# A change to a kernel

A Trainium2 kernel in raw Bass. Each change is traced through the code before it is run; then its result is given, and at the end why.

## The inputs

The reference program's inputs, by name, type and shape:

~~~text
x: float32 [2, 256, 128]
ctx_1024: float32 [2, 512, 128]
mask_BxS2_bf1: bool [2, 512]
mask_BxS2_bk0: bool [2, 512]
L0_attn_Wq: float32 [128, 128]
L0_attn_Aq: float32 [128, 8]
L0_attn_Bq: float32 [8, 128]
L0_attn_Wk: float32 [128, 128]
L0_attn_Ak: float32 [128, 8]
L0_attn_Bk: float32 [8, 128]
L0_attn_Wv: float32 [128, 128]
L0_attn_Av: float32 [128, 8]
L0_attn_Bv: float32 [8, 128]
L0_attn_Wp: float32 [128, 128]
L0_xattn_ln1_s: float32 [128]
L0_xattn_ln1_b: float32 [128]
L0_xattn_lnc_s: float32 [128]
L0_xattn_lnc_b: float32 [128]
L0_xattn_Wq: float32 [128, 1024]
L0_xattn_Wkv: float32 [128, 2048]
L0_xattn_null_kv: float32 [2, 64]
L0_xattn_Wo: float32 [1024, 128]
L0_xattn_lno_s: float32 [128]
L0_xattn_lno_b: float32 [128]
L0_ffn_gate_w: float32 [8, 128]
L0_ffn_balance_bias: float32 [8]
L0_ffn_w1: float32 [8, 256, 128]
L0_ffn_w2: float32 [8, 128, 256]
L1_attn_Wq: float32 [128, 128]
L1_attn_bq: float32 [128]
L1_attn_Wk: float32 [128, 128]
L1_attn_bk: float32 [128]
L1_attn_Wv: float32 [128, 128]
L1_attn_bv: float32 [128]
L1_attn_Wo: float32 [128, 128]
L1_attn_bo: float32 [128]
L1_xattn_Wq: float32 [128, 128]
L1_xattn_bq: float32 [128]
L1_xattn_Wk: float32 [128, 128]
L1_xattn_bk: float32 [128]
L1_xattn_Wv: float32 [128, 128]
L1_xattn_bv: float32 [128]
L1_xattn_Wo: float32 [128, 128]
L1_xattn_bo: float32 [128]
L1_ffn_gate_w: float32 [64, 128]
L1_ffn_gate_b: float32 [64]
L1_ffn_w1: float32 [64, 88, 128]
L1_ffn_w2: float32 [64, 128, 88]
L1_ffn_w3: float32 [64, 88, 128]
L1_ffn_ws1: float32 [176, 128]
L1_ffn_ws2: float32 [128, 176]
L1_ffn_ws3: float32 [176, 128]
~~~

## The kernel

This version passes the check below. Parts that the changes do not touch are left out, as marked.

~~~python
from contextlib import ExitStack
import numpy as np
import concourse.bass as bass
from concourse import mybir
P = 128
B, T, S2 = 2, 256, 512
N = B * T
NT = N // P
H = 16
DH = P // H
XC = 8
XD = 64
E0, F0, K0 = 8, 256, 2
E1, F1, K1, CAP = 64, 88, 6, 64
# ... lines 15 to 22 left out
F32, F16, BF16, U8 = mybir.dt.float32, mybir.dt.float16, mybir.dt.bfloat16, mybir.dt.uint8
ALU = mybir.AluOpType
ACT = mybir.ActivationFunctionType
AX = mybir.AxisListType.X
ds = bass.ds
# ... lines 28 to 34 stand in the diff
    p = np.arange(P)
    c = np.zeros((P, C_ALL), np.float32)
    c[:, C_ID:C_ID + P] = np.eye(P)
    c[:, C_KM:C_KM + 4] = p[:, None] % 32 // DH == np.arange(4)
    slope = np.float32(2.0 ** -0.5 * (2.0 ** -0.5) ** np.arange(H))
    heads = [8 * (i // 4) + i % 4 + 4 * k for i in range(PAIRS_A) for k in range(2)]
    c[:, C_SL:C_SL + 2 * H] = np.repeat(slope[heads], 2)
    c[:, C_QS] = -np.float32(DH ** -0.5) / slope[p // DH]
    j = np.arange(P)
    near = np.where(j[None] <= p[:, None], j[None] - p[:, None], 1e34)
    c[:, C_REL:C_REL + BLK] = np.concatenate([near, j[None] - p[:, None] - P, near], 1)
    c[:, C_SUM:C_SUM + P] = p[:, None] == p[None] // 64 * 64 + 32 + np.where(p[None] % 64 < 32, p[None] % 32 // DH, 0)
# ... lines 47 to 53 stand in the diff
    g[:, G_ID:G_ID + P] = np.eye(P)
    g[:, G_SLOT:G_SLOT + E1 * CAP] = np.arange(E1 * CAP)[None] // E1 + 1
    return c, g
def decoder(nc, x, ctx, mask_x0, mask_x1, consts, halfs, cols, rows, gate_rows, lora, w_a0, w_x0, wq_t_x0, wo_x0, null_kv,
            gate0, w_e0, w_a1, w_x1, w_out, gate1, w13_e1, w2_e1, ws13, ws2, out):
    with ExitStack() as stack:
        def sb(name, shape, dt=F32):
            return stack.enter_context(nc.sbuf_tensor(name, shape, dt))
        def sem(name):
            return stack.enter_context(nc.semaphore(name))
        ps = stack.enter_context(nc.psum_tensor("ps", [P, 8, 512], F32))
        PT_BANK, O_BANK, Y_BANK = 4, 6, 7
        cs = sb("cs", [P, C_ALL])
        hs = sb("hs", [P, G_ALL], F16)
        vec = sb("vec", [P, len(COLS)])
        row = sb("row", [P, len(ROWS), P])
        grow = sb("grow", [P, E0 + E1])
        ident = cs[:, C_ID:C_ID + P]
        ident16 = hs[:, G_ID:G_ID + P]
# ... lines 73 to 77 left out
        WRING = 4
# ... lines 79 to 82 left out
        g1w = sb("g1w", [P, E1])
# ... lines 84 to 86 left out
        RING = 4
        w13r = sb("w13r", [P, RING, 4, F1])
        w2r = sb("w2r", [F1, RING, 2, P])
        mask_words = sb("mask_words", [P, 2, B, S2 // 4], mybir.dt.uint32)
        maskb = mask_words[:].bitcast(U8)
        X = sb("X", [P, NT, P])
        XB = sb("XB", [P, NT, P])
        R = sb("R", [P, NT, P])
# ... lines 95 to 101 stand in the diff
        QT = sb("QT", [P, N])
        OT = sb("OT", [P, N])
        VM = sb("VM", [P, 4, 8, 4, VW])
        region = sb("region", [P, 8192])
        def part_of(buffer, first, **sizes):
            names = " ".join(sizes)
            width = int(np.prod(list(sizes.values())))
            return buffer[:, first:first + width].rearrange(f"p ({names}) -> p {names}", **sizes)
# ... lines 110 to 125 left out
        zh = sb("zh", [P, P], F16)
        region2 = sb("region2", [P, 5120])
        KM = part_of(region2, 3072, r=4, c=N)
        KX = part_of(region2, 0, r=4, c=N)
# ... lines 130 to 133 left out
        TR = tuple(part_of(region, 4104 + 1024 * i, t=4, q=T) if i < HR - 1 else part_of(region2, 4096, t=4, q=T)
                   for i in range(HR))
        KC = part_of(region2, 0, i=2, s=S2)
        QC = part_of(region2, 1024, i=2, q=T)
        VC = part_of(region2, 1536, i=3, t=4, d=P)
        OC = sb("OC", [P, XC, T])
        OC_late = (part_of(CN[:].rearrange("p t d -> p (t d)"), 0, c=4, q=T), part_of(region2, 3072, c=4, q=T))
# ... lines 141 to 150 left out
        PNT = sb("PNT", [H, N])
# ... lines 152 to 175 left out
        EX = part_of(CNf, 0, t=NT, e=E1)
        SC = part_of(CNf, 256, t=NT, e=E1)
        SB = part_of(CNf, 512, t=NT, e=E1 + 2)
        T8 = sb("T8", [P, NT, 8])
        MARK = 1e38
        RP = sb("RP", [P, NT, E1 + 2])
        SEL = part_of(npf, 256, t=NT, e=E1)
        SELh = sb("SELh", [P, NT, E1], F16)
        WT = part_of(npf, 512, t=NT, e=E1)
        XH = sb("XH", [P, NT, P], F16)
        XL = sb("XL", [P, NT, P], F16)
        QS = sb("QS", [P, NT, E1], F16)
        PH = region[:].bitcast(F16).rearrange("p (t s e) -> p t s e", t=NT, s=CAP)
        XBT = part_of(region2, 0, e=E1, s=CAP)
        e0f = e0w[:].rearrange("p e k f -> p (e k f)")
        ZG = part_of(e0f[0:F1, :], 0, k=2, n=N)
        ZH = part_of(e0f[0:F1, :], 1024, k=2, n=N)
# ... lines 193 to 199 stand in the diff
            small = sem("load_small")
            late = sem("load_late")
            x = sem("load_x")
            consts = sem("load_consts")
            halfs = sem("load_halfs")
            lora = sem("load_lora")
            w_a0 = sem("load_w_a0")
            ctx = sem("load_ctx")
# ... lines 208 to 246 left out
        ring_full = tuple(sem(f"weights_in_{r}") for r in range(4))
        X0_FULL = 16 * 2 * XC // WRING
# ... lines 249 to 302 left out
        A0_STEPS = tuple(range(16)) + 3 * (None,)
        L1_STEPS = tuple(range(16, 32)) + 2 * (None,) + tuple(range(32, 48)) + 3 * (None,)
        def run_pairs(eng, pair, ahead=0):
            for t in range(RING):
                pair(t, t)
            with eng.Fori(1, PAIRS // RING - ahead) as i:
                for r in range(RING):
                    pair(RING * i + r, r)
            for t in range(PAIRS - RING * ahead, PAIRS + 2):
                pair(t, t % RING)
        def known(t):
            return isinstance(t, int)
# ... lines 315 to 325 left out
        class e1:
# ... lines 327 to 332 left out
            queue = sem("e1_queue")
            parts = sem("e1_parts")
            onehot = sem("e1_onehot")
            gather_ps = sem("e1_gather_ps")
            gather_act = sem("e1_gather_act")
# ... lines 338 to 345 stand in the diff
            hg = sem("e1_hg")
            y = sem("e1_y")
            ys = sem("e1_ys")
            added = sem("e1_added")
        PAIRS = E1 // 2
        block = stack.enter_context(nc.Block())
        @block.sync
        def _(sp):
            sp.dma_start(lora_sb[:], lora).then_inc(ld.lora, 16)
            sp.dma_start(X[:], x.rearrange("(t p) d -> p t d", p=P)).then_inc(ld.x, 16)
            sp.dma_start(cs[:, 0:C_NH], consts[:, 0:C_NH]).then_inc(ld.consts, 16)
            sp.dma_start(wa0[:], w_a0).then_inc(ld.w_a0, 16)
            sp.dma_start(hs[:, 0:G_SLOT], halfs[:, 0:G_SLOT]).then_inc(ld.halfs, 16)
            sp.dma_start(nkv[:], null_kv).then_inc(ld.small, 16)
            sp.dma_start(cs[:, C_NH:], consts[:, C_NH:]).then_inc(ld.small, 16)
            sp.dma_start(wqt, wq_t_x0).then_inc(ld.wo_all, 16)
            sp.dma_start(wo_all[:], wo_x0).then_inc(ld.wo_all, 16)
            sp.dma_start(vec[:], cols).then_inc(ld.small, 16)
            sp.dma_start(row[:], rows.broadcast_to([P, len(ROWS), P])).then_inc(ld.small, 16)
            sp.dma_start(grow[:], gate_rows.broadcast_to([P, E0 + E1])).then_inc(ld.small, 16)
            sp.dma_start(mask_words[:, 0], mask_x0.broadcast_to([P, B, S2 // 4])).then_inc(ld.small, 16)
            sp.dma_start(mask_words[:, 1], mask_x1.broadcast_to([P, B, S2 // 4])).then_inc(ld.small, 16)
            sp.dma_start(wout[:], w_out).then_inc(ld.late, 16)
            sp.dma_start(g0w[:], gate0).then_inc(ld.late, 16)
            sp.dma_start(wa1[:], w_a1).then_inc(ld.late, 16)
            sp.dma_start(wx1[:], w_x1).then_inc(ld.late, 16)
            sp.dma_start(g1w[:], gate1).then_inc(ld.late, 16)
            sp.dma_start(ws13_sb[:], ws13).then_inc(ld.late, 16)
            sp.dma_start(ws2_sb[:], ws2).then_inc(ld.late, 16)
            sp.dma_start(hs[:, G_SLOT:], halfs[:, G_SLOT:]).then_inc(ld.late, 16)
            for u in range(WRING):
                sp.dma_start(x0ring[:, u], w_x0[u]).then_inc(ring_full[u], 16)
            sp.dma_start(e0w[:], w_e0).then_inc(ld.late, 16)
            for u in range(WRING, UNITS):
# ... lines 380 to 396 stand in the diff
                sp.dma_start(tiles_out[:, 2 * half:2 * half + 2], X[:, 2 * half:2 * half + 2]).then_inc(stored, 16)
            sp.wait_ge(stored, 32)
        @block.gpsimd
        def _(pool):
            nc.gpsimd.memset(zh[:], 0.0).then_inc(const_ready, 1)
# ... lines 402 to 418 left out
            def based(b, n, which):
# ... lines 420 to 422 left out
                nc.gpsimd.tensor_tensor(XB[:, tiles], X[:, tiles],
                                        base[:, which, :].unsqueeze(1).broadcast_to([P, 2, P]),
# ... lines 425 to 436 left out
            for v in range(2 * UNITS):
# ... lines 438 to 445 left out
                if v < 2 * UNITS - 2:
                    for q in range(2):
                        last = nc.gpsimd.tensor_scalar(SR[:, v % HR, q, 0:S2], SR[:, v % HR, q, 0:S2], XI[:, v % HR, q:q + 1],
                                                       None, ALU.mult)
                    last.then_inc(x0.probs, 1)
                nc.gpsimd.tensor_tensor(PNN[:, 2 * b:2 * b + 2, h:h + 1], SR[:, v % HR, :, S2:SW],
                                        XI[:, v % HR, :].unsqueeze(2), ALU.mult).then_inc(x0.null_p, 1)
# ... lines 453 to 459 left out
                if v == 4:
                    pool.wait_ge(ln_done, normed(nm.A0_1))
                    pool.wait_ge(ld.small, SMALL)
                    nc.gpsimd.tensor_tensor(XB[:], X[:], row[:, 1, :].unsqueeze(1).broadcast_to([P, NT, P]),
# ... lines 464 to 485 left out
        def _(pe):
            def turn(k, n=None, bank=Y_BANK, tiles=range(NT), first=0):
                for i, t in enumerate(tiles):
                    if n is not None:
                        pe.wait_ge(ln_done, normed(n, i + 1))
                    last = nc.tensor.transpose(ps[:, bank, first + i * P:first + (i + 1) * P], k[:, t, :], ident)
                last.then_inc(turned, 1)
            def score(g):
                stage, (b, pair, r), bank = stage_of(g), place_of(g), 2 * (g % 2)
# ... lines 495 to 502 left out
                if stage == A1:
                    for c in range(T // W):
                        for k in range(2):
                            rows = slice(64 * pair + 32 * k, 64 * pair + 32 * k + 32)
                            if c:
                                shown = keys[rows, r, b * T + W * (c - 1):b * T + W * (c + 1)]
                            else:
                                shown = keys[rows, r, b * T:b * T + W].unsqueeze(1).broadcast_to([32, 2, W])
                            last = nc.tensor.matmul(
                                ps[W * (c % 2):W * (c % 2) + W, bank + k, (c // 2) * P:(c // 2 + 1) * P],
                                QT[rows, b * T + c * W:b * T + (c + 1) * W], shown, start=True, stop=True)
                            if c == T // W - 1:
                                last.then_inc(att.scores, 1)
                else:
                    for q in range(2):
                        for k in range(2):
                            rows = slice(64 * pair + 32 * k, 64 * pair + 32 * k + 32)
                            last = nc.tensor.matmul(ps[:, bank + k, q * P:q * P + (q + 1) * P],
                                                    QT[rows, b * T + q * P:b * T + (q + 1) * P],
                                                    keys[rows, r, b * T:b * T + (q + 1) * P], start=True, stop=True)
                            if q == 1:
                                last.then_inc(att.scores, 1)
            def flip(g):
                for k in range(2):
# ... lines 527 to 529 left out
                    for j in range(2 if stage_of(g) == A1 else 3):
                        last = nc.tensor.transpose(ps[:, PT_BANK + k, j * P:(j + 1) * P],
                                                   SRA[:, g % RING_A, k, j * P:(j + 1) * P], ident)
                    last.then_inc(att.flipped, 1)
            def attend(g):
                stage, j, (b, pair, r) = stage_of(g), seq_of(g), place_of(g)
# ... lines 536 to 545 left out
                for c in range(T // W if stage == A1 else 2):
                    for k in range(2):
# ... lines 548 to 552 left out
                        last = nc.tensor.matmul(
                            ps[64 * k:64 * k + VW, O_BANK, pair * T + span.start:pair * T + span.stop],
                            v[:, 2 * pair + k, :], PTA[:, g % RING_A, k, probs],
# ... lines 556 to 566 left out
            def sums(j):
                pe.wait_ge(att.heads_out, j + 1)
                for i in range(4):
                    last = nc.tensor.transpose(ps[:, Y_BANK, i * P:(i + 1) * P], OS[:, i // 2, i % 2 * P:(i % 2 + 1) * P],
                                               ident)
                last.then_inc(att.sums, 1)
            def spread(j):
                pe.wait_ge(att.inverse, 2 * j + 2)
                for i in range(4):
                    last = nc.tensor.transpose(ps[:, Y_BANK, i * P:(i + 1) * P],
                                               RX[:, i, :], ident)
# ... lines 578 to 628 left out
            def project_q(u, bank=J_BANK, first=0):
                b = u // XC
                pe.wait_ge(ring_full[u % WRING], 16 * (u // WRING + 1))
                nc.tensor.matmul(ps[:, bank, first:first + T], x0ring[:, u % WRING, 0, :], XT[:, b * T:(b + 1) * T],
                                 start=True, stop=True).then_inc(x0.q_ps, 1)
            def project_k(u, bank=J_BANK):
                b = u // XC
                pe.wait_ge(ring_full[u % WRING], 16 * (u // WRING + 1))
# ... lines 637 to 644 left out
            def x0_score(u):
                pe.wait_ge(x0.q, u + 1)
                pe.wait_ge(x0.k, u + 1)
                for q in range(2):
                    for k in range(2):
                        if u and q == 0:
                            pe.wait_ge(x0.neg, 2 * u - 1 + k)
                        rows = slice(XD * k, XD * k + XD)
                        nc.tensor.matmul(ps[:, S_BANK + 2 * k + q, :], QC[rows, u % 2, q * P:(q + 1) * P],
                                         KC[rows, u % 2, :], start=True, stop=True).then_inc(x0.scores, 1)
# ... lines 655 to 810 left out
            def shared_keys():
                for t in range(NT):
                    last = nc.tensor.transpose(ps[:, PT_BANK, t * P:(t + 1) * P], C[:, 4 * (t // 2) + t % 2, :], ident)
                last.then_inc(turned, 1)
                for b in range(B):
                    for t in range(4):
                        last = nc.tensor.matmul(ps[:, PT_BANK + 1, b:b + 1], C[:, 4 * b + t, :], mean_col[:],
                                                start=(t == 0), stop=(t == 3))
                last.then_inc(x1m.mean_ps, 1)
            def window_queries(b):
# ... lines 821 to 824 left out
                nc.tensor.matmul(ps[:, Y_BANK if b else PT_BANK, 0:T], wa1[:, 0, :], part,
# ... lines 826 to 851 left out
            nc.tensor.matmul(ps[:, PT_BANK + 1, B:2 * B], wx1[:, 2, :], MC[:], start=True, stop=True).then_inc(x1m.value_ps, 1)
# ... lines 853 to 858 left out
            for k in range(3):
                value = MVB[:, k - 1:k] if k else vec[:, 6:7]
                last = nc.tensor.matmul(ps[:, PT_BANK, k * P:(k + 1) * P], value.broadcast_to([P, P]),
# ... lines 862 to 953 left out
            for t in range(NT):
                last = nc.tensor.matmul(ps[:, 4, t * E1:(t + 1) * E1], XT[:, t * P:(t + 1) * P], g1w[:],
# ... lines 956 to 961 left out
            pe.wait_ge(e1.sel, SEL_DONE)
            for t in range(NT):
                for j in range(t + 1):
                    g = G_CUM if j == t else G_ONE
# ... lines 966 to 971 stand in the diff
                    nc.tensor.matmul(ps[:, O_BANK, t * P:(t + 1) * P], ZH[:, k, t * P:(t + 1) * P], ws2_sb[:, k, :],
                                     start=(t == 0 and k == 0), stop=False, skip_group_check=True)
            pe.wait_ge(e1.parts, 2)
            for g in range(8):
                for t in range(NT):
                    if t == 0:
                        pe.wait_ge(e1.onehot, g + 1)
                    if t == 0 and g >= 4:
                        pe.wait_ge(e1.gather_act, g - 3)
                    for part in (XH, XL):
                        last = nc.tensor.matmul(ps[:, g % 4, :], part[:, t, :],
                                                PH[:, t, 8 * g:8 * g + 8, :].rearrange("p s e -> p (s e)"),
                                                start=(t == 0 and part is XH), stop=(t == NT - 1 and part is XL))
                last.then_inc(e1.gather_ps, 1)
            pe.wait_ge(e1.gather_act, 8)
# ... lines 987 to 1001 stand in the diff
                                                start=True, stop=True)
                    last.then_inc(e1.hidden, 1)
                if not known(t) or 1 <= t < PAIRS + 1:
                    q, rr = 1 - p, (r - 1) % RING
                    pe.wait_ge(e1.hg, t)
                    if not known(t) or t >= 3:
                        pe.wait_ge(e1.ys, t - 2)
                    for k in range(2):
                        last = nc.tensor.matmul(ps[k * CAP:(k + 1) * CAP, 4 + q, 0:P], HG[:, q, k * CAP:(k + 1) * CAP],
                                                w2r[:, rr, k, :], start=True, stop=True)
# ... lines 1012 to 1017 stand in the diff
                    last.then_inc(e1.added, 1)
# ... lines 1019 to 1025 stand in the diff
                if stage == A1:
                    act.wait_ge(att.neg, g + 1)
                    act.wait_ge(att.flipped, 2 * (g - RING_A) + 2)
                else:
                    act.wait_ge(att.peak, g + 1 - (16 if stage == X1 else 0))
                for k in range(2):
                    scale = -(2.0 ** (-(8 * pair + 4 * k + r + 1) / 2)) if stage == A0 else -1.0
# ... lines 1033 to 1038 left out
            def flip_out(g):
# ... lines 1040 to 1042 left out
                for k in range(2):
                    act.wait_ge(att.flipped, 2 * g + k + 1)
                    nc.scalar.copy(PTA[:, g % RING_A, k, 0:w], ps[:, PT_BANK + k, 0:w]).then_inc(att.flip_act, 1)
# ... lines 1046 to 1052 left out
            def heads_out(j):
                act.wait_ge(att.heads, PAIRS_A * (j + 1))
                nc.scalar.copy(OS[:].rearrange("p s q -> p (s q)"), ps[:, O_BANK, :]).then_inc(att.heads_out, 1)
            def values(j, src):
# ... lines 1057 to 1062 left out
                else:
                    act.wait_ge(const_ready, 3)
                    first = VM[:, 0, 4 * b + (1 if stage == A0 else 0), 0, 0:1].offset
                    cells = bass.AP(VM, first, [[VM_ROW, P], [VM_ROW // 4 + DH, 4], [VW, n], [1, DH]])
                nc.scalar.copy(cells, src.rearrange("p (w r d) -> p r w d", r=4, d=DH)).then_inc(att.vm, 1)
            def queries(j, src):
# ... lines 1069 to 1071 left out
                if stage == A0:
                    ins = nc.scalar.mul(part, src, cs[:, C_QS:C_QS + 1])
# ... lines 1074 to 1077 left out
            def turn_out(n, dst, src):
                act.wait_ge(turned, n)
                nc.scalar.copy(dst, src).then_inc(turned_out, 1)
# ... lines 1081 to 1084 left out
            def null_scores(b, bank, first):
                act.wait_ge(x0.sn_ps, b + 1)
                nc.scalar.mul(SN[:, 2 * b:2 * b + 2], ps[:, bank, first:first + 2 * H].rearrange("p (t h) -> p t h", t=2),
                              -H ** -0.5).then_inc(x0.sn, 1)
            def q_out(u, bank=6, first=0):
                act.wait_ge(x0.q_ps, u + 1)
                nc.scalar.mul(QC[:, u % 2, :], ps[:, bank, first:first + T], -H ** -0.5).then_inc(x0.q, 1)
            def k_out(u, bank=6):
                act.wait_ge(x0.k_ps, u + 1)
                nc.scalar.copy(KC[:, u % 2, :], ps[:, bank, :]).then_inc(x0.k, 1)
# ... lines 1095 to 1101 left out
            def v_out(u, bank=6):
                act.wait_ge(x0.v_ps, u + 1)
                nc.scalar.copy(VC[:, u % 3].rearrange("p t d -> p (t d)"), ps[:, bank, :]).then_inc(x0.v, 1)
            def x0_flip_out(v):
                act.wait_ge(x0.flipped, 2 * v + 2)
                if v >= HR:
                    act.wait_ge(x0.heads, v // 2 - 1)
                nc.scalar.copy(TR[v % HR][:, 2:4, :].rearrange("p t q -> p (t q)"), ps[:, 5, :]).then_inc(x0.flip_act, 1)
            turn_out(1, XT[:], ps[:, Y_BANK, :])
            queries(0, ps[:, PT_BANK, 0:T])
            values(0, ps[:, Y_BANK, 0:T])
            def between_a0(t):
                if t == 1:
                    act.wait_ge(x0.nvo_ps, 1)
                    nc.scalar.copy(nvo[:], ps[0:H, Y_BANK, 0:P])
                    nc.scalar.copy(WN[:], ps[:, Y_BANK, P:P + H]).then_inc(x0.nvo, 1)
# ... lines 1118 to 1121 left out
                if t == 7 or t == 9:
# ... lines 1123 to 1125 left out
                    nc.scalar.activation(CNT[:, k * S2:(k + 1) * S2], ps[:, Y_BANK, :], ACT.Identity, bias=vec[:, 3:4],
# ... lines 1127 to 1141 left out
            for u in range(UNITS):
# ... lines 1143 to 1148 left out
                if u == 10:
                    act.wait_ge(x0.pnt_ps, 1)
                    nc.scalar.copy(PNT[:, 0:T], ps[0:H, 6, T:2 * T]).then_inc(x0.pnt, 1)
                if u == 15:
                    turn_out(6, XT[:, 0:T], ps[:, 6, 0:T])
                if u >= 1:
                    x0_flip_out(2 * u - 2)
# ... lines 1156 to 1159 left out
                if u >= 1:
                    x0_flip_out(2 * u - 1)
                if u + 1 < UNITS:
                    v_out(u + 1)
                if u == 10:
                    act.wait_ge(x0.out, 1)
                    nc.scalar.copy(XN[:, 0:2, :].rearrange("p t d -> p (t d)"), ps[:, 6, 0:T]).then_inc(x0.out_copied, 1)
# ... lines 1167 to 1176 left out
            x0_flip_out(2 * UNITS - 2)
            silu(1)
            x0_flip_out(2 * UNITS - 1)
            act.wait_ge(x0.pnt_ps, 2)
            nc.scalar.copy(PNT[:, T:2 * T], ps[0:H, 6, 0:T]).then_inc(x0.pnt, 1)
            silu(2)
            silu(3)
            turn_out(7, CT[:], ps[:, PT_BANK, :])
            act.wait_ge(x1m.mean_ps, 1)
            nc.scalar.copy(MC[:], ps[:, PT_BANK + 1, 0:B]).then_inc(x1m.mean, 1)
# ... lines 1187 to 1190 left out
            for n in range(E0, 2 * E0):
# ... lines 1192 to 1195 left out
                if n == E0 + 5:
                    queries(2, ps[:, PT_BANK, 0:T])
# ... lines 1198 to 1225 left out
            attention(L1_STEPS, between_l1)
            heads_out(5)
            turn_out(14, XT[:, T:2 * T], ps[:, Y_BANK, 0:T])
            act.wait_ge(e1.low, 1)
            for t in range(NT):
# ... lines 1231 to 1236 stand in the diff
                act.wait_ge(e1.gather_ps, g + 1)
                nc.scalar.copy(XBT[:, :, 8 * g:8 * g + 8].rearrange("p e s -> p s e"),
                               ps[:, g % 4, :].rearrange("p (s e) -> p s e", s=8)).then_inc(e1.gather_act, 1)
# ... lines 1240 to 1249 stand in the diff
                    nc.scalar.activation(GG[:, p, :], ps[0:F1, 2 + p, 0:2 * CAP], ACT.Silu).then_inc(e1.silu, 1)
                if not known(t) or 1 <= t < PAIRS + 1:
                    q = 1 - p
                    act.wait_ge(e1.y, t)
                    if not known(t) or t >= 3:
                        act.wait_ge(e1.added, t - 2)
                    nc.scalar.copy(YS[:, q, :], ps[:, 4 + q, 0:P]).then_inc(e1.ys, 1)
            run_pairs(act, pair)
        @block.vector
        def _(dve):
# ... lines 1260 to 1272 left out
            def norm_apply(n, src, dst):
                dve.wait_ge(ln_rstd, n + 1)
                for t in range(NORM_TILES[n]):
                    nc.vector.tensor_scalar(dst[:, t, :], src[:, t, :], mv[:, t, 0:1], rstd[:, t:t + 1],
                                            ALU.subtract, ALU.mult).then_inc(ln_done, 1)
# ... lines 1278 to 1280 left out
            def lows(g):
# ... lines 1282 to 1290 left out
                terms = negrel[:, b, :] if stage == X1 else cs[:, C_REL:C_REL + BLK]
# ... lines 1292 to 1301 left out
                if stage == A0:
                    i = g % PAIRS_A
                    nc.vector.tensor_tensor(NM[:, slot, :], MN[:, slot, :], cs[:, C_SL + 4 * i:C_SL + 4 * i + 4],
                                            ALU.mult).then_inc(att.peak, 1)
# ... lines 1306 to 1313 left out
            def inverted(j):
# ... lines 1315 to 1318 left out
                for u in range(2):
                    last = nc.vector.tensor_copy(
                        RX.rearrange("p s (k u c) -> p (s k) u c", k=2, u=2)[:, :, u, :].rearrange("p s (r d) -> p s r d", d=DH),
                        RZ[:].rearrange("p s k r -> p (s k) r").unsqueeze(3).broadcast_to([P, 8, 4, DH]))
                last.then_inc(att.inverse, 1)
            def divided(j):
                dve.wait_ge(att.spread, j + 1)
                nc.vector.tensor_tensor(OT[:], OS[:].rearrange("p s q -> p (s q)"), ps[:, Y_BANK, :],
                                        ALU.mult).then_inc(att.divided, 1)
# ... lines 1328 to 1337 left out
            def keys(j, src, bias):
                stage, b = j // B, j % B
                dve.wait_ge(att.k_ps, j + 1)
                for r in range(4):
                    dst, mask = (KX if stage == X1 else KM)[:, r, b * T:(b + 1) * T], cs[:, C_KM + r:C_KM + r + 1]
                    if bias is None:
                        nc.vector.tensor_scalar(dst, src, mask, None, ALU.mult).then_inc(att.km, 1)
                    else:
                        nc.vector.tensor_scalar(dst, src, bias, mask, ALU.add, ALU.mult).then_inc(att.km, 1)
            dve.wait_ge(weff_ps, 1)
            dve.wait_ge(ld.w_a0, 16)
            nc.vector.scalar_tensor_tensor(wa0[:], ps[:, 0, 0:3 * P].rearrange("p (k d) -> p k d", k=3), 2.0,
                                           wa0[:], ALU.mult, ALU.add).then_inc(weff, 1)
            dve.wait_ge(ld.consts, 16)
            keys(0, ps[:, O_BANK, 0:T], None)
            def between_a0(t):
                if t == 0:
                    dve.wait_ge(ld.small, SMALL)
                    nc.vector.tensor_scalar(nk2[:], cs[:, C_HALF:C_HALF + 2], nkv[:, 0:1], None, ALU.mult)
                    nc.vector.tensor_scalar(nv16[:].rearrange("p c h -> p (c h)"), cs[:, C_NH:C_NH + XC * H], nkv[:, 1:2],
                                            None, ALU.mult).then_inc(x0.null_w, 1)
                if t == 1:
                    dve.wait_ge(ld.ctx, 16)
                    norm_stats(nm.CN0, C[:, 0:4], EPS_X)
                if t == 2:
                    norm_apply(nm.CN0, C[:, 0:4], CN[:, 0:4])
# ... lines 1364 to 1366 left out
                if t == 5:
                    norm_stats(nm.CN1, C[:, 4:8], EPS_X)
                if t == 6:
                    norm_apply(nm.CN1, C[:, 4:8], CN[:, 4:8])
                if t == 8:
                    nc.vector.tensor_scalar(negpad[:], maskb[:, 0], -BIG, BIG, ALU.mult, ALU.add).then_inc(x0.negpad, 1)
# ... lines 1373 to 1399 left out
            def inverse(v):
# ... lines 1401 to 1404 left out
                if v >= 2 * UNITS - 2:
                    dve.wait_ge(x0.inverse, v + 1)
                    for q in range(2):
                        last = nc.vector.tensor_scalar(SR[:, v % HR, q, 0:S2], SR[:, v % HR, q, 0:S2], XI[:, v % HR, q:q + 1],
                                                       None, ALU.mult)
                    last.then_inc(x0.last_probs, 1)
            def x0_flip_out(v):
                dve.wait_ge(x0.flipped, 2 * v + 1)
                if v >= HR:
                    dve.wait_ge(x0.heads, v // 2 - 1)
                nc.vector.tensor_copy(TR[v % HR][:, 0:2, :].rearrange("p t q -> p (t q)"), ps[:, 4, :]).then_inc(x0.flip_dve, 1)
# ... lines 1416 to 1418 left out
            def affine(b):
                dve.wait_ge(ln_done, normed(nm.OUT_1 if b else nm.OUT_0))
                nc.vector.tensor_tensor(half(R, b), half(XN, b), row[:, 0, :].unsqueeze(1).broadcast_to([P, 2, P]),
                                        ALU.mult).then_inc(x0.affine, 1)
                dve.wait_ge(x0.affine, 2 * b + 1)
                dve.wait_ge(x0.base, 1)
                nc.vector.tensor_tensor(half(R, b), half(R, b), half(XB, b), ALU.add).then_inc(x0.affine, 1)
                dve.wait_ge(x0.affine, 2 * b + 2)
            dve.wait_ge(x0.sn, 1)
            for u in range(UNITS):
# ... lines 1429 to 1434 stand in the diff
                    norm_stats(nm.OUT_0, half(XN, 0), EPS_X)
# ... lines 1436 to 1443 stand in the diff
                    norm_stats(nm.A0_1, half(R, 1), EPS_POST)
                if u >= 1:
                    x0_flip_out(2 * u - 1)
                inverse(2 * u + 1)
# ... lines 1448 to 1463 left out
            def by_expert(a):
                return a.unsqueeze(3).broadcast_to([P, 2, E0, E0])
            def by_rival(a):
                return a.unsqueeze(2).broadcast_to([P, 2, E0, E0])
            def gate_input(b):
                dve.wait_ge(e0.logits, b + 1)
                nc.vector.tensor_tensor(half(Z0, b), ps[:, 6, T:T + 2 * E0].rearrange("p (t e) -> p t e", t=2),
                                        grow[:, 0:E0].unsqueeze(1).broadcast_to([P, 2, E0]), ALU.add).then_inc(e0.route, 1)
            def route(b):
                ez, gs, gt, eq = half(EZ0, b), half(GS0, b), half(GT0, b), half(EQ0, b)
                rk, sg, sm, iv = half(RK0, b), half(SG0, b), half(SM0, b), half(IV0, b)
                dve.wait_ge(e0.ez, b + 1)
                then(nc.vector.tensor_scalar(ez, ez, 1.0, None, ALU.add))
                then(nc.vector.reciprocal(gs, ez))
# ... lines 1478 to 1484 stand in the diff
                then(nc.vector.tensor_reduce(sm, sg, AX, ALU.add))
                then(nc.vector.tensor_scalar(sm, sm, 1e-6, None, ALU.add))
                then(nc.vector.reciprocal(iv, sm))
                then(nc.vector.tensor_tensor(half(comb0, b), sg, iv.unsqueeze(2).broadcast_to([P, 2, E0]), ALU.mult))
            def accumulate(n):
# ... lines 1490 to 1493 left out
                for t in range(2):
                    tile = 2 * b + t
                    last = nc.vector.scalar_tensor_tensor(R[:, tile, :], ps[:, 2 + n % 2, t * P:(t + 1) * P],
                                                          comb0[:, tile, e:e + 1], (R if e else X)[:, tile, :],
                                                          ALU.mult, ALU.add)
                last.then_inc(e0.acc, 1)
            gate_input(0)
            x0_flip_out(2 * UNITS - 2)
            x0_flip_out(2 * UNITS - 1)
# ... lines 1503 to 1518 left out
            nc.vector.tensor_scalar(scaled_bq[:, 0:1], vec[:, 4:5], -DH ** -0.5, None, ALU.mult)
            nc.vector.tensor_scalar(scaled_bq[:, 1:2], vec[:, 7:8], -DH ** -0.5, None, ALU.mult).then_inc(x1m.bias, 1)
            dve.wait_ge(x1m.flag, 1)
            nc.vector.tensor_scalar(peak_limit[:], all_out[:], BIG * 1e6, 1e20, ALU.mult, ALU.add).then_inc(x1m.flag, 1)
            nc.vector.tensor_scalar(keep[:], all_out[:], -1.0, 1.0, ALU.mult, ALU.add).then_inc(x1m.flag, 1)
            accumulate(4)
            dve.wait_ge(x1m.value_ps, 1)
            nc.vector.tensor_scalar(MVB[:], ps[:, PT_BANK + 1, B:2 * B], all_out[:], vec[:, 9:10], ALU.mult,
# ... lines 1527 to 1529 left out
            nc.vector.tensor_scalar(wout[:, 2], wout[:, 2], keep[:], None, ALU.mult).then_inc(x1m.kept, 1)
            accumulate(6)
            dve.wait_ge(x1m.base_ps, 1)
            for k in range(3):
                nc.vector.tensor_tensor(base[:, k, :], ps[:, PT_BANK, k * P:(k + 1) * P], row[:, 3 if k else 2, :],
# ... lines 1535 to 1541 left out
            for n in range(E0, 2 * E0):
                accumulate(n)
                if n == E0 + 1:
                    nc.vector.tensor_scalar(negrel[:], cs[:, C_REL:C_REL + BLK].unsqueeze(1).broadcast_to([P, B, BLK]),
                                            1e20, BIG, ALU.is_ge, ALU.mult).then_inc(x1m.rel, 1)
                if n == E0 + 2:
                    dve.wait_ge(x1m.rel, 1)
                    nc.vector.scalar_tensor_tensor(negrel[:, :, 0:P], shown[:, :, 0:P], BIG, negrel[:, :, 0:P],
                                                   ALU.mult, ALU.add)
                    nc.vector.scalar_tensor_tensor(negrel[:, :, P:BLK], shown, BIG, negrel[:, :, P:BLK],
                                                   ALU.mult, ALU.add).then_inc(x1m.rel, 1)
# ... lines 1553 to 1590 left out
            def each(a):
                return a.unsqueeze(2).broadcast_to([P, NT, E1])
# ... lines 1593 to 1598 left out
            then1(nc.vector.tensor_reduce(MX[:], ps[:, 4, 0:NT * E1].rearrange("p (t e) -> p t e", t=NT), AX, ALU.max))
            nc.vector.tensor_scalar(NMX[:], MX[:], -1.0, None, ALU.mult).then_inc(e1.low, 1)
# ... lines 1601 to 1606 left out
            then1(nc.vector.tensor_tensor(SC[:], EX[:], each(MX[:]), ALU.mult))
            nc.vector.memset(SB[:, :, E1:], MARK)
            then1(nc.vector.tensor_tensor(SB[:, :, 0:E1], SC[:], grow[:, E0:].unsqueeze(1).broadcast_to([P, NT, E1]), ALU.add))
            for t in range(NT):
                last = nc.vector.max(T8[:, t, :], SB[:, t, 0:E1])
# ... lines 1612 to 1617 left out
            then1(nc.vector.tensor_tensor(SEL[:], RP[:, :, 0:E1], SB[:, :, 0:E1], ALU.is_lt))
            then1(nc.vector.tensor_copy(SELh[:], SEL[:]))
            then1(nc.vector.tensor_tensor(WT[:], SEL[:], SC[:], ALU.mult))
            assert chosen[0] == SEL_DONE, chosen
            dve.wait_ge(e1.count_ps, 1)
            nc.vector.tensor_tensor(QS[:], ps[:, 5, 0:NT * E1].rearrange("p (t e) -> p t e", t=NT), SEL[:],
                                    ALU.mult).then_inc(e1.queue, 1)
            dve.wait_ge(e1.z_silu, 1)
            nc.vector.tensor_tensor(ZH[:], ZG[:], ps[0:F1, 2:4, :], ALU.mult).then_inc(e1.z_mult, 1)
            dve.wait_ge(e1.queue, 1)
            dve.wait_ge(ld.late, LATE)
            for g in range(8):
                slots = hs[:, G_SLOT + 8 * E1 * g:G_SLOT + 8 * E1 * (g + 1)].rearrange("p (s e) -> p s e", e=E1)
# ... lines 1631 to 1647 stand in the diff
                    if not known(t) or t >= 2:
# ... lines 1649 to 1657 stand in the diff
            dve.wait_ge(e1.router, 1)
            norm(nm.LAST, R, X, EPS_POST)
def kernel(**inputs):
    import concourse.bacc as bacc
    from concourse.bass_utils import run_bass_kernel_spmd
    def a(name):
        return np.asarray(inputs[name])
    def t(name):
        return a(name).T
    def by_pairs(w):
        rows = np.zeros((2, 2, 64, P), np.float32)
        rows[:, :, 0:32] = w.reshape(2, 2, 32, P)
        return rows.reshape(2, P, P).transpose(1, 0, 2)
    consts, halfs = shape_constants()
    zeros = np.zeros
    arrays = {
        "x": a("x").reshape(N, P),
        "ctx": a("ctx_1024").reshape(B * S2, P),
        "mask_x0": a("mask_BxS2_bf1").view(np.uint32).reshape(1, B, S2 // 4),
        "mask_x1": a("mask_BxS2_bk0").view(np.uint32).reshape(1, B, S2 // 4),
        "consts": consts,
        "halfs": halfs,
        "cols": np.stack([a(n) for n in ("L0_xattn_ln1_s", "L0_xattn_ln1_b", "L0_xattn_lnc_s", "L0_xattn_lnc_b",
                                         "L1_attn_bq", "L1_attn_bk", "L1_attn_bv",
                                         "L1_xattn_bq", "L1_xattn_bk", "L1_xattn_bv")], 1),
        "rows": np.stack([a(n) for n in ("L0_xattn_lno_s", "L0_xattn_lno_b", "L1_attn_bo", "L1_xattn_bo")])[None],
        "gate_rows": np.concatenate([a("L0_ffn_balance_bias"), a("L1_ffn_gate_b")])[None],
        "lora": np.stack([a("L0_attn_Bq"), a("L0_attn_Bk"), a("L0_attn_Bv"),
                          t("L0_attn_Aq"), t("L0_attn_Ak"), t("L0_attn_Av")], 1),
        "w_a0": np.stack([t("L0_attn_Wq"), t("L0_attn_Wk"), t("L0_attn_Wv")], 1),
        "w_x0": np.stack([a("L0_xattn_Wq").reshape(P, XC, P).transpose(1, 0, 2),
                          a("L0_xattn_Wkv")[:, :XC * P].reshape(P, XC, P).transpose(1, 0, 2),
                          a("L0_xattn_Wkv")[:, XC * P:].reshape(P, XC, P).transpose(1, 0, 2)], 2),
        "wq_t_x0": t("L0_xattn_Wq").reshape(XC, P, P).transpose(1, 0, 2),
        "wo_x0": a("L0_xattn_Wo").reshape(XC, P, P).transpose(1, 0, 2),
        "null_kv": np.concatenate([t("L0_xattn_null_kv")] * 2),
        "gate0": t("L0_ffn_gate_w"),
        "w_e0": np.stack([a("L0_ffn_w1").transpose(2, 0, 1),
                          a("L0_ffn_w2").reshape(E0, P, 2, P).transpose(3, 0, 2, 1).reshape(P, E0, F0)], 2),
        "w_a1": np.stack([t("L1_attn_Wq"), t("L1_attn_Wk"), t("L1_attn_Wv"), t("L1_attn_Wo")], 1),
        "w_x1": np.stack([a("L1_xattn_Wq"), a("L1_xattn_Wk"), a("L1_xattn_Wv"), a("L1_xattn_Wo")], 1),
        "w_out": np.stack([by_pairs(t("L0_attn_Wp")), by_pairs(t("L1_attn_Wo")), by_pairs(a("L1_xattn_Wo"))], 1),
        "gate1": t("L1_ffn_gate_w"),
        "w13_e1": np.stack([a("L1_ffn_w1"), a("L1_ffn_w3")], 1).reshape(E1 // 2, 4, F1, P).transpose(0, 3, 1, 2),
        "w2_e1": a("L1_ffn_w2").reshape(E1 // 2, 2, P, F1).transpose(0, 3, 1, 2),
        "ws13": np.stack([a("L1_ffn_ws1"), a("L1_ffn_ws3")]).reshape(4, F1, P).transpose(2, 0, 1),
        "ws2": a("L1_ffn_ws2").reshape(P, 2, F1).transpose(2, 1, 0),
# ... lines 1705 to 1707 left out
    for name, v in arrays.items():
        arrays[name] = v = np.ascontiguousarray(v)
        args.append(nc.dram_tensor(f"in_{name}", v.shape, mybir.dt.from_np(v.dtype), kind="ExternalInput").ap())
    result = nc.dram_tensor("out_0", (N, P), F32, kind="ExternalOutput").ap()
    decoder(nc, *args, result)
    r = run_bass_kernel_spmd(nc, [{f"in_{k}": v for k, v in arrays.items()}], core_ids=[0])
    return np.asarray(r.results[0]["out_0"]).reshape(B, T, P)
~~~

## The check

Each version is built for the chip and then run in the instruction-level simulator with its race detector on. The run must end, and the outputs must be finite and agree with the reference within bounds. A version can fail by a data race, a semaphore race, a deadlock, NaN or inf, wrong values, a read of memory that it has not written, or a refusal by the build. The simulator fills memory that was never written with NaN and refuses most reads of bytes that still belong to an earlier tile.

## Change 1, to the kernel above

~~~diff
--- before.py
+++ after.py
@@ -28,7 +28,8 @@
 COLS = ["ln1_s", "ln1_b", "lnc_s", "lnc_b", "a1_bq", "a1_bk", "a1_bv", "x1_bq", "x1_bk", "x1_bv"]
 ROWS = ["lno_s", "lno_b", "a1_bo", "x1_bo"]
 C_ID, C_KM, C_SL, C_QS, C_REL, C_SUM, C_NH, C_HALF, C_LT = 0, 128, 132, 164, 165, 549, 677, 805, 807
-C_ALL = C_LT + E0 * E0
+C_PLACE = C_LT + E0 * E0
+C_ALL = C_PLACE + 1
 G_CUM, G_ONE, G_ID, G_SLOT = 0, 128, 640, 768
 G_ALL = G_SLOT + E1 * CAP
 def shape_constants():
@@ -47,7 +48,8 @@
     c[:, C_NH:C_NH + XC * H] = (np.arange(H)[None, None] == 2 * np.arange(XC)[None, :, None] + (p // XD)[:, None, None]
                                 ).reshape(P, XC * H)
     c[:, C_HALF:C_HALF + 2] = p[:, None] // XD == np.arange(2)
-    c[:, C_LT:C_ALL] = (np.arange(E0)[None] < np.arange(E0)[:, None]).reshape(1, E0 * E0)
+    c[:, C_PLACE] = p % CAP + 1
+    c[:, C_LT:C_PLACE] = (np.arange(E0)[None] < np.arange(E0)[:, None]).reshape(1, E0 * E0)
     g = np.zeros((P, G_ALL), np.float16)
     g[:, G_CUM:G_CUM + P] = p[:, None] <= j[None]
     g[:, G_ONE:G_ONE + 512] = 1
@@ -95,7 +97,8 @@
         XT = sb("XT", [P, N])
         XN = sb("XN", [P, NT, P])
         XTP = sb("XTP", [P, B, PAD])
-        C = sb("C", [P, 8, P])
+        C_flat = sb("C", [P, 8 * P])
+        C = C_flat[:].rearrange("p (t d) -> p t d", t=8)
         CN = sb("CN", [P, 8, P])
         CNT = sb("CNT", [P, B * S2])
         CT = sb("CT", [P, N])
@@ -193,7 +196,12 @@
         PM = part_of(e0f, 2048, i=RING, n=N)
         GG = sb("GG", [F1, 2, 2 * CAP])
         HG = sb("HG", [F1, 2, 2 * CAP])
-        PW = sb("PW", [P, 2, NT, 2 * CAP])
+        HALF, ROW = N // 2, N // 2 + N
+        QWT = sb("QWT", [E1, ROW])
+        queue_weight_rows = nc.dram_tensor("queue_weight_rows", (E1, ROW), F32)
+        rows_in = sb("rows_in", [P, ROW])
+        QW = tuple(a[:, first:first + ROW]
+                   for a, first in ((C_flat, 0), (CNT, 0), (region2, 4096), (rows_in, 0)))
         YS = sb("YS", [P, 2, P])
         SMALL, LATE = 7 * 16, 9 * 16
         class ld:
@@ -338,8 +346,9 @@
             zh_ps = sem("e1_zh_ps")
             z_silu = sem("e1_z_silu")
             z_mult = sem("e1_z_mult")
-            pw = sem("e1_pw")
-            pw_t = sem("e1_pw_t")
+            rows_ps = sem("e1_rows_ps")
+            rows = sem("e1_rows")
+            rows_stored = sem("e1_rows_stored")
             pm = sem("e1_pm")
             hidden = sem("e1_hidden")
             silu = sem("e1_silu")
@@ -380,17 +389,32 @@
                 sp.wait_ge(x0.q_ps, u - WRING + 1)
                 sp.wait_ge(x0.v_ps, u - WRING + 1)
                 sp.dma_start(x0ring[:, u % WRING], w_x0[u % XC]).then_inc(ring_full[u % WRING], 16)
+            def load_weights(t, r):
+                if known(t):
+                    pair_13, pair_2 = w13_e1[t], w2_e1[t]
+                else:
+                    pair_13 = w13_e1[ds(t, 1)].rearrange("a p k d -> (a p) k d")
+                    pair_2 = w2_e1[ds(t, 1)].rearrange("a p k d -> (a p) k d")
+                sp.dma_start(w13r[:, r], pair_13).then_inc(ring_full[r], 16)
+                sp.dma_start(w2r[:, r], pair_2).then_inc(ring_full[r], 16)
+            def load_rows(t, r):
+                for k in range(2):
+                    sp.dma_start(QW[r][k * CAP:(k + 1) * CAP, :],
+                                 queue_weight_rows[ds(2 * t + k, 1), :].broadcast_to([CAP, ROW])).then_inc(ring_full[r], 16)
             for r in range(RING):
                 sp.wait_ge(ring_full[r], X0_FULL)
-                sp.dma_start(w13r[:, r], w13_e1[r]).then_inc(ring_full[r], 16)
-                sp.dma_start(w2r[:, r], w2_e1[r]).then_inc(ring_full[r], 16)
+                load_weights(r, r)
+            sp.wait_ge(e1.rows, 2)
+            sp.dma_start(queue_weight_rows[:, :], QWT[:]).then_inc(e1.rows_stored, 16)
+            sp.wait_ge(e1.rows_stored, 16)
+            for r in range(RING):
+                load_rows(r, r)
             with sp.Fori(1, PAIRS // RING) as i:
                 for r in range(RING):
                     sp.wait_ge(e1.y, RING * i + r - RING + 1)
-                    sp.dma_start(w13r[:, r], w13_e1[ds(RING * i + r, 1)].rearrange("a p k d -> (a p) k d")
-                                 ).then_inc(ring_full[r], 16)
-                    sp.dma_start(w2r[:, r], w2_e1[ds(RING * i + r, 1)].rearrange("a p k d -> (a p) k d")
-                                 ).then_inc(ring_full[r], 16)
+                    load_weights(RING * i + r, r)
+                    sp.wait_ge(e1.pm, RING * i + r - RING + 1)
+                    load_rows(RING * i + r, r)
             tiles_out = out.rearrange("(t p) d -> p t d", p=P)
             for half in range(2):
                 sp.wait_ge(ln_done, normed(nm.LAST, 2 * half + 2))
@@ -966,6 +990,11 @@
                     last = nc.tensor.matmul(ps[:, 5, t * E1:(t + 1) * E1], hs[:, g:g + P], SELh[:, j, :],
                                             start=(j == 0), stop=(j == t))
             last.then_inc(e1.count_ps, 1)
+            pe.wait_ge(e1.queue, 1)
+            for t in range(NT):
+                nc.tensor.transpose(ps[0:E1, Y_BANK, t * P:(t + 1) * P], WT[:, t, :], ident)
+                last = nc.tensor.matmul(ps[0:E1, PT_BANK, t * P:(t + 1) * P], QS[:, t, :], ident16, start=True, stop=True)
+            last.then_inc(e1.rows_ps, 1)
             pe.wait_ge(e1.z_mult, 1)
             for t in range(NT):
                 for k in range(2):
@@ -987,15 +1016,9 @@
             def pair(t, r):
                 p = r % 2
                 if not known(t) or t < PAIRS:
-                    pe.wait_ge(e1.pw, t + 1)
-                    if not known(t) or t >= 2:
-                        pe.wait_ge(e1.pm, t - 1)
-                    for k in range(NT):
-                        last = nc.tensor.transpose(ps[:, p, k * P:(k + 1) * P], PW[:, p, k, :], ident)
-                    last.then_inc(e1.pw_t, 1)
                     if not known(t) or t >= 2:
                         pe.wait_ge(e1.hg, t - 1)
-                    pe.wait_ge(ring_full[r], X0_FULL + (((t - r) * (32 // RING) + 32) if not known(t) else 32 * (t // RING + 1)))
+                    pe.wait_ge(ring_full[r], X0_FULL + (((t - r) * (64 // RING) + 64) if not known(t) else 64 * (t // RING + 1)))
                     for k in range(4):
                         last = nc.tensor.matmul(ps[0:F1, 2 + p, k * CAP:(k + 1) * CAP], w13r[:, r, 2 * (k % 2) + k // 2, :],
                                                 XBT[:, ds(2 * t + k % 2, 1), :].rearrange("p e s -> p (e s)"),
@@ -1012,6 +1035,7 @@
                     last.then_inc(e1.y, 1)
                 if not known(t) or t >= 2:
                     pe.wait_ge(e1.ys, t - 1)
+                    pe.wait_ge(e1.pm, t - 1)
                     for k in range(NT):
                         last = nc.tensor.matmul(ps[:, O_BANK, k * P:(k + 1) * P], PM[:, (r - 2) % RING, k * P:(k + 1) * P], YS[:, p, :],
                                                 start=False, stop=False, skip_group_check=True)
@@ -1019,7 +1043,7 @@
             run_pairs(pe, pair)
         @block.scalar
         def _(act):
-            act.dma_start(C[:], ctx.rearrange("(t p) d -> p t d", p=P)).then_inc(ld.ctx, 16)
+            act.dma_start(C, ctx.rearrange("(t p) d -> p t d", p=P)).then_inc(ld.ctx, 16)
             nc.scalar.preload_act_table(ACT.Exp)
             def exps(g):
                 stage, (b, pair, r) = stage_of(g), place_of(g)
@@ -1231,6 +1255,9 @@
                 last = nc.scalar.activation(EX[:, t, :], ps[:, 4, t * E1:(t + 1) * E1], ACT.Exp, bias=NMX[:, t:t + 1],
                                             accum_out=SX[:, t:t + 1])
             last.then_inc(e1.ex, 1)
+            act.wait_ge(e1.rows_ps, 1)
+            nc.scalar.copy(QWT[:, 0:HALF].bitcast(F16), ps[0:E1, PT_BANK, :]).then_inc(e1.rows, 1)
+            nc.scalar.copy(QWT[:, HALF:ROW], ps[0:E1, Y_BANK, :]).then_inc(e1.rows, 1)
             act.wait_ge(e1.zh_ps, 1)
             nc.scalar.activation(ZG[:], ps[0:F1, 0:2, :], ACT.Silu).then_inc(e1.z_silu, 1)
             for g in range(8):
@@ -1240,10 +1267,6 @@
             def pair(t, r):
                 p = r % 2
                 if not known(t) or t < PAIRS:
-                    act.wait_ge(e1.pw_t, t + 1)
-                    if not known(t) or t >= 4:
-                        act.wait_ge(e1.added, t - 3)
-                    nc.scalar.copy(PM[:, r, :], ps[:, p, :]).then_inc(e1.pm, 1)
                     act.wait_ge(e1.hidden, t + 1)
                     if not known(t) or t >= 2:
                         act.wait_ge(e1.hg, t - 1)
@@ -1429,6 +1452,8 @@
                 x0_lows(2 * u)
                 if u == 0:
                     divided(1)
+                if u >= 1:
+                    x0_flip_out(2 * u - 2)
                 x0_lows(2 * u + 1)
                 if u == 11:
                     dve.wait_ge(x0.out_copied, 1)
@@ -1436,8 +1461,6 @@
                 if u == 12:
                     affine(0)
                     norm_stats(nm.POST_0, half(R, 0), EPS_POST)
-                if u >= 1:
-                    x0_flip_out(2 * u - 2)
                 inverse(2 * u)
                 if u == 0:
                     resid(1)
@@ -1478,7 +1501,7 @@
                 nc.vector.tensor_tensor(gt, by_rival(gs), by_expert(gs), ALU.is_gt)
                 then(nc.vector.tensor_tensor(eq, by_rival(gs), by_expert(gs), ALU.is_equal))
                 then(nc.vector.tensor_tensor(eq.rearrange("p t a b -> p t (a b)"), eq.rearrange("p t a b -> p t (a b)"),
-                                             cs[:, C_LT:C_ALL].unsqueeze(1).broadcast_to([P, 2, E0 * E0]), ALU.mult))
+                                             cs[:, C_LT:C_PLACE].unsqueeze(1).broadcast_to([P, 2, E0 * E0]), ALU.mult))
                 then(nc.vector.tensor_tensor(gt, gt, eq, ALU.add))
                 then(nc.vector.tensor_reduce(rk, gt, AX, ALU.add))
                 then(nc.vector.scalar_tensor_tensor(sg, rk, K0 - 0.5, gs, ALU.is_lt, ALU.mult))
@@ -1631,17 +1654,8 @@
                 nc.vector.tensor_tensor(PH[:, :, 8 * g:8 * g + 8], slots.unsqueeze(1).broadcast_to([P, NT, 8, E1]),
                                         QS[:].unsqueeze(2).broadcast_to([P, NT, 8, E1]),
                                         ALU.is_equal).then_inc(e1.onehot, 1)
-            def weights(t, p):
-                if not known(t) or t >= 2:
-                    dve.wait_ge(e1.pw_t, t - 1)
-                nc.vector.tensor_tensor(PW[:, p].rearrange("p t (e s) -> p t e s", e=2),
-                                        PH[:, :, :, ds(2 * t, 2)].rearrange("p t s e -> p t e s"),
-                                        WT[:, :, ds(2 * t, 2)].unsqueeze(3).broadcast_to([P, NT, 2, CAP]),
-                                        ALU.mult).then_inc(e1.pw, 1)
             def pair(t, r):
                 p = r % 2
-                if not known(t) or t < PAIRS - 1:
-                    weights(t + 1, 1 - p)
                 if not known(t) or t < PAIRS:
                     dve.wait_ge(e1.hidden, t + 1)
                     dve.wait_ge(e1.silu, t + 1)
@@ -1649,9 +1663,12 @@
                         dve.wait_ge(e1.y, t - 1)
                     nc.vector.tensor_tensor(HG[:, p, :], GG[:, p, :], ps[0:F1, 2 + p, 2 * CAP:4 * CAP],
                                             ALU.mult).then_inc(e1.hg, 1)
-            dve.wait_ge(e1.onehot, 8)
-            weights(0, 0)
-            run_pairs(dve, pair, ahead=1)
+                    if not known(t) or t >= 4:
+                        dve.wait_ge(e1.added, t - 3)
+                    dve.wait_ge(ring_full[r], X0_FULL + (((t - r) * (64 // RING) + 64) if not known(t) else 64 * (t // RING + 1)))
+                    nc.vector.scalar_tensor_tensor(PM[:, r, :], QW[r][:, 0:HALF].bitcast(F16), cs[:, C_PLACE:C_PLACE + 1],
+                                                   QW[r][:, HALF:ROW], ALU.is_equal, ALU.mult).then_inc(e1.pm, 1)
+            run_pairs(dve, pair)
             dve.wait_ge(e1.added, PAIRS)
             nc.vector.tensor_tensor(R[:], ps[:, O_BANK, :].rearrange("p (t d) -> p t d", t=NT), X[:],
                                     ALU.add).then_inc(e1.router, 1)
~~~

### Trace

1. Hunks in order.
 - Constants: column `C_PLACE` is added to `cs`; `C_LT:C_ALL` becomes `C_LT:C_PLACE`.
 - `C` becomes a rearranged view of `C_flat`.
 - `PW` goes. `QWT`, DRAM `queue_weight_rows`, `rows_in` and the tuple `QW` come in.
 - Semaphores `pw`, `pw_t` become `rows_ps`, `rows`, `rows_stored`.
 - SP: `load_weights`, `load_rows`, and a DRAM round trip. `ring_full[r]` now rises 64 per trip.
 - PE: four transposes into bank 7 and four matmuls into bank 4. The per-pair transposes in banks 0 and 1 go, and a `pm` wait is added.
 - ACT: two copies into `QWT`; the `PM` copy goes.
 - DVE: in X0, `x0_flip_out(2 * u - 2)` moves ahead of `x0_lows(2 * u + 1)`. In e1, `PM` is built by `scalar_tensor_tensor`, and `ahead=1` goes.

2. Constants. `C_PLACE` = 807 + 64 = 871 and `C_ALL` = 872, so the 64 columns from 807 still hold the tie mask that `route` reads. The load `cs[:, C_NH:]` covers column 871 under `ld.small`, and DVE waits for `SMALL` in `between_a0`. The column is written before its first read.

3. New space. `ROW` = 256 + 512 = 768 words, 3072 bytes. `QWT` and `rows_in` add 6144 bytes and `PW` returned 2*4*128*4 = 4096, so growth is 2048 bytes plus 4. Many allocations are left out, so no total can be formed.

4. Are the four `QW` slots in bounds and dead? `C_flat` and `CNT` hold 1024 words each. The `region2` slot is 4096..4863 of 5120, and `XBT` ends at 64*64 = 4096, so they touch without overlap. `KM` (3072..5119) and the last `TR` (4096..5119) share those bytes, but they belong to the A0/A1 and X0 stages. The slot DMAs follow `sp.wait_ge(e1.rows, 2)`, which follows ACT after `rows_ps`, PE after `queue`, and DVE after the routing. Earlier PE, ACT and DVE work on those buffers therefore lies upstream. Left-out lines could alias `CNT`; the printed lines show no e1 use of it.

5. Are the PE additions fed? PE waits `e1.queue` 1, whose instruction writes `QS`. `WT` is written earlier on DVE by `then1`, and `assert chosen[0] == SEL_DONE` puts it within the count PE waited for through `e1.sel`. `ident16` is in columns 640..767 of `hs`, the same DMA as the `G_CUM` columns PE has just used. Transpose: [128,64] gives [64,128]. Matmul: `QS` [128,64] against the identity [128,128] gives [64,128]. Both fit `ps[0:E1, ...]`.

6. Banks 4 and 7. Bank 4 held the logits; ACT's exps and DVE's max finish before `sel`. Bank 7 was last shown read by `turn_out(14, ...)`, which feeds `XT` and hence the logits. Each bank-4 matmul has `start=True`. The Trainium skill's PSUM page says this clears the written bits of the whole bank, not its data; no group here continues accumulating, so earlier columns stay intact. The running sum in bank 6 is not touched.
 The next writer of bank 4 is y of pair 0 at PE trip 1. It follows `pe.wait_ge(e1.gather_act, 8)`, and ACT, a strict FIFO, made both `QWT` copies before those gather copies. Closed.

7. Does the early exchange close a cycle? ACT, after `ex`, waits `rows_ps`; that needs `queue`, hence `count_ps`, hence `sel`, hence `ex`. ACT then waits `zh_ps` and makes `z_silu`; DVE, after `queue`, waits `z_silu` and makes `z_mult`; PE waits that after `rows_ps`. The `zh_ps` producer is left out, but this hunk puts no unmet ACT signal before a printed PE step that feeds it. No cycle shows.

8. `QWT` and DRAM. `QWT[:, 0:HALF].bitcast(F16)` is 512 halves, matching 512 PSUM columns, and columns 256..767 take the weights, so all 64 rows are complete before the store. Can counts packed in pairs look like fp32 NaN when the DMA moves them as F32? Counts are at most 512, fp16 0x6000, so the exponent field cannot be all ones. SP waits `rows_stored` 16 before reading back, which is the ordering the DMA page demands between dependent DMAs.

9. Semaphore counts. `X0_FULL` = 64. First trips: w13, w2 and two row loads bring `ring_full[0]` to 128; PE and DVE at t=0 wait 64 + 64*1 = 128. At t=17 (i=4, r=1): 64 + 16*16 + 64 = 384, five trips. At t=31: 64 + 28*16 + 64 = 576, eight trips.
 Can trip i+1 fill in for an unfinished trip i, the hazard the DMA page warns of? SP issues t=4 only after `e1.y` >= 1. PE made that y after its own wait of 128, so all four earlier DMAs had landed. DVE's later wait for 128 was already met. Closed.

10. Slot reuse at t=4, r=0. `w13r` and `w2r` are rewritten after y of pair 0, their last read. `QW[0]` is rewritten after `e1.pm` >= 1, DVE's only read. `PM[:, 0]` is rewritten after `added` >= 1; PE reads pair 0 through `(r - 2) % RING` at trip 2 and increments `added` there. At PE trip 2, `pm` >= 1 covers the pair-0 write. At t=33, `pm` >= 32 matches 32 DVE writes.

11. Pair-loop deadlock? DVE at t waits `added` >= t-3, made at PE trip t-2, which needs `pm` >= t-3 from DVE pair t-4. SP for t needs y t-3, made at PE trip t-3, and that same `pm`. All dependencies point back. With `ahead=0`, `run_pairs` gives 0..3, 4..31, then 32 and 33, which DVE skips.

12. Values and operands. Partition k*64+s should carry expert 2t+k, place s+1. `load_rows` broadcasts row 2t+k over 64 partitions, and `p % CAP + 1` gives 1..64, matching `G_SLOT`. The operands are fp16 in0, fp32 in1 and an fp32 [P,1] scalar, all in SBUF from partition 0, so the vector page's quadrant hazard does not arise. `PM` occupies words 2048..4095 of `e0f` (8*2*256 = 4096), in bounds and clear of `ZH`.

13. The moved X0 call. `x0_flip_out(2 * u - 2)` waits `x0.flipped` >= 4u-3 and, once v reaches `HR`, `x0.heads`. Could PE need `x0_lows(2 * u + 1)` before it flips v = 2u-2? `x0_score(u+1)` waits `x0.neg` up to 2u+2, so a PE order with that whole score ahead of the flip would close a cycle. That PE order, lines 655-810, is left out. The flip's own input, probabilities of v = 2u-2, rests on `inverse(2u-2)`, run on DVE in the previous trip. ACT also takes that flip in the middle of trip u. No printed line closes a cycle; the point remains open.

14. Weighing. The riskiest new access is DVE's read of `QW[r]`, closed by its wait on `ring_full[r]` at a full multiple of 64, with reuse closed by `sp.wait_ge(e1.pm, ...)`. The remaining risks are a hang from the moved X0 flip, then space or an alias in left-out lines; none is shown to occur. The forecast is a pass.

Verdict before the run: it passes the check (chance of passing: 77 in 100).

### Result

The version passed the check.

## Why change 1 passed

A near version produced NaN or inf:

~~~text
NonfiniteError: QWT has 96 nan elements, 0.09765625%
~~~

From that version to this one:

~~~diff
--- before.py
+++ after.py
@@ -197,9 +197,9 @@
         GG = sb("GG", [F1, 2, 2 * CAP])
         HG = sb("HG", [F1, 2, 2 * CAP])
-        ROW = 3 * N
-        QWT = sb("QWT", [E1, ROW], F16)
-        queue_weight_rows = nc.dram_tensor("queue_weight_rows", (E1, ROW), F16)
-        rows_in = sb("rows_in", [P, ROW // 2])
-        QW = tuple(a[:].bitcast(F16)[:, 2 * first:2 * first + ROW]
+        HALF, ROW = N // 2, N // 2 + N
+        QWT = sb("QWT", [E1, ROW])
+        queue_weight_rows = nc.dram_tensor("queue_weight_rows", (E1, ROW), F32)
+        rows_in = sb("rows_in", [P, ROW])
+        QW = tuple(a[:, first:first + ROW]
                    for a, first in ((C_flat, 0), (CNT, 0), (region2, 4096), (rows_in, 0)))
         YS = sb("YS", [P, 2, P])
@@ -1257,6 +1257,6 @@
             last.then_inc(e1.ex, 1)
             act.wait_ge(e1.rows_ps, 1)
-            nc.scalar.copy(QWT[:, 0:N], ps[0:E1, PT_BANK, :]).then_inc(e1.rows, 1)
-            nc.scalar.copy(QWT[:, N:ROW].bitcast(F32), ps[0:E1, Y_BANK, :]).then_inc(e1.rows, 1)
+            nc.scalar.copy(QWT[:, 0:HALF].bitcast(F16), ps[0:E1, PT_BANK, :]).then_inc(e1.rows, 1)
+            nc.scalar.copy(QWT[:, HALF:ROW], ps[0:E1, Y_BANK, :]).then_inc(e1.rows, 1)
             act.wait_ge(e1.zh_ps, 1)
             nc.scalar.activation(ZG[:], ps[0:F1, 0:2, :], ACT.Silu).then_inc(e1.z_silu, 1)
@@ -1667,6 +1667,6 @@
                         dve.wait_ge(e1.added, t - 3)
                     dve.wait_ge(ring_full[r], X0_FULL + (((t - r) * (64 // RING) + 64) if not known(t) else 64 * (t // RING + 1)))
-                    nc.vector.scalar_tensor_tensor(PM[:, r, :], QW[r][:, 0:N], cs[:, C_PLACE:C_PLACE + 1],
-                                                   QW[r][:, N:ROW].bitcast(F32), ALU.is_equal, ALU.mult).then_inc(e1.pm, 1)
+                    nc.vector.scalar_tensor_tensor(PM[:, r, :], QW[r][:, 0:HALF].bitcast(F16), cs[:, C_PLACE:C_PLACE + 1],
+                                                   QW[r][:, HALF:ROW], ALU.is_equal, ALU.mult).then_inc(e1.pm, 1)
             run_pairs(dve, pair)
             dve.wait_ge(e1.added, PAIRS)
~~~

The change could most easily have broken by reading one buffer's bytes under a type that makes them NaN. `QWT` holds fp16 counts beside fp32 weights. The near version declared it `sb("QWT", [E1, ROW], F16)` with `ROW = 3 * N` and wrote the weights through `QWT[:, N:ROW].bitcast(F32)`. The checker's message counts NaN elements of `QWT`: 64 * 1536 = 98304 elements, and 96 of them is 0.09765625%, so it counted fp16 elements. Half of a valid fp32 weight can have all five fp16 exponent bits set and a non-zero mantissa. That these halves lie in the weight part is inferred; the message gives no positions.

This version reverses the view: `QWT = sb("QWT", [E1, ROW])` is F32, and the counts go through `QWT[:, 0:HALF].bitcast(F16)`. A count is at most 512, fp16 0x6000, so a pair read as one fp32 word never has exponent bits all ones. The weights are real fp32 values. The rule is that each operand is judged in the dtype of the view through which an instruction or a DMA reads it; `sp.dma_start(queue_weight_rows[:, :], QWT[:])` reads `QWT` with no bitcast, so here that is the declared type. The bytes moved are the same in both versions, so harm on a chip is unlikely (not run).

Slot reuse holds through `sp.wait_ge(e1.pm, RING * i + r - RING + 1)` and the wait on `ring_full[r]`.

The trace in hindsight. Step 8 decided it: it asked whether counts packed in pairs look like fp32 NaN and closed that with 0x6000; the near version's message bears on the same question for the reverse packing, not on that bound. It did not ask about the reverse packing, which this version does not have. Recounted: 128, 384 and 576 in step 9, `pm` 32 in step 10, and 2048 plus 4 bytes in step 3 all hold. Step 13 rested on the left-out PE order, and steps 3, 4 and 7 partly on left-out lines; the pass settles space, and it settles the `CNT` alias and the moved flip for the simulator's run only.

To carry over. When one buffer holds two float types through `bitcast`, check whether each part's bit patterns can be NaN in the dtype of every view through which an instruction or a DMA reads them (the declared type where the read takes no bitcast); small fp16 counts read as F32 cannot, while fp32 weights read as F16 can.
